# A change to a kernel

A Trainium2 kernel in raw Bass. Each change is traced through the code before it is run; then its result is given, and at the end why.

## The kernel

This version passes the check below. Parts that the changes do not touch are left out, as marked.

~~~python
import concourse.bass as bass
from concourse import mybir
F32 = mybir.dt.float32
BF16 = mybir.dt.bfloat16
F32R = mybir.dt.float32r
ALU = mybir.AluOpType
ACT = mybir.ActivationFunctionType
AX = mybir.AxisListType.X
P = 128
C = 256
CT = C // P
NB, T = 4, 256
TOK = NB * T
TT = TOK // P
HALF = 512
NH = TOK // HALF
# ... lines 17 to 21 left out
def half(h):
    return slice(h * HALF, (h + 1) * HALF)
def tile(i, n=P):
    return slice(i * n, (i + 1) * n)
def flat(a):
    return a.rearrange("p a b -> p (a b)")
class Steps:
    def __init__(self, nc, name):
        self.sem, self.n = nc.alloc_semaphore(name), 0
    def tick(self):
        self.n += 1
        return self.n
class Signal:
    def __init__(self, sem, base=0):
        self.sem, self.base, self.total = sem, base, base
    def up(self, n=1):
        self.total += n
        return self.sem
    def at(self, n):
        return self.sem, self.base + n
class Kernel:
    def __init__(self, nc, d, out):
        self.nc, self.d, self.out = nc, d, out
        self.base = (nc.sbuf_base + 63) // 64 * 64
# ... lines 46 to 52 stand in the diff
        self.ones = b("ones", [P, P])
        self.vecs = b("vecs", [P, d["vecs"].shape[1]])
        self.eps = b("eps", [P, 4])
        self.tf, self.gain = b("tf", [P, NB]), b("gain", [P, NB])
        self.decay = b("decay", [P, NCOND, CT, NB])
        self.factor_at = [self.base + i * 4 * CT * TOK for i in range(3)]
        self.factors = [b(f"factor{i}", [P, CT, TOK]) for i in range(3)]
        self.low = self.base
        self.kv, self.kvg = b("side", [P, CT, TOK]), b("side_gain", [P, CT, TOK])
        self.ek, self.ekv = b("ek", [P, CT, TOK]), b("ekv", [P, CT, TOK])
        first = self.base
        self.m_cond = b("cond", [P, NB, d["cond"].shape[1]])
        self.at(first)
        self.euk = b("wkv_euk", [P, TOK])
        self.nf, self.df = b("wkv_nf", [P, TOK]), b("wkv_df", [P, TOK])
        self.nb = [b(f"wkv_nb{i}", [P, TOK]) for i in range(2)]
        self.db = [b(f"wkv_db{i}", [P, TOK]) for i in range(2)]
        self.high = self.base
    def buf(self, name, shape, dt=F32):
# ... lines 72 to 74 left out
        a = self.nc.alloc_sbuf_tensor_at(name, shape, dt, offset=self.base)
        self.base += (size + 31) // 32 * 32
        return a
    def at(self, base):
        self.base = base
# ... lines 80 to 87 left out
    def vcol(self, name, n=0):
        at = self.d["vec_offsets"][name] + n
        return self.vecs[:, at:at + 1]
    def eps_col(self, v):
        return self.eps[:, EPS[v]:EPS[v] + 1]
    def v_tick(self):
        return self.v_steps.tick()
    def a_tick(self):
        return self.a_steps.tick()
# ... lines 97 to 100 left out
def mm(e, out, pairs, start=True, stop=True):
    last = None
    for n, (lhs, rhs) in enumerate(pairs):
        last = e.matmul(out, lhs, rhs, start=start and n == 0, stop=stop and n == len(pairs) - 1, skip_group_check=True)
    return last
# ... lines 106 to 108 left out
def wkv_vector(k, e, jobs):
    for at, (l, ct) in enumerate(jobs):
# ... lines 111 to 114 left out
        e.tensor_scalar(k.euk[:, :], k.kv[:, ct, :], k.vcol("cond_u", l * CT + ct), 30.0, ALU.add, ALU.min).then_inc(k["wkv_exponent"].up(), 1)
        yield
        for b in range(NB):
            dec = k.decay[:, l, ct, b:b + 1]
            now, later = slice(b * T, (b + 1) * T), slice(b * T + 1, (b + 1) * T)
            for x, before, behind in ((k.ekv, k.nf, nb), (k.ek, k.df, db)):
                xs = x[:, ct, now]
                e.tensor_tensor_scan(before[:, later], xs[:, 0:T - 1], dec.to_broadcast([P, T - 1]), 0.0, ALU.add, ALU.mult).then_inc(k.v_steps.sem, 1)
                k.v_tick()
                yield
                e.tensor_tensor_scan(behind[:, now][:, ::-1], dec.to_broadcast([P, T]), xs[:, ::-1], 0.0, ALU.mult, ALU.add).then_inc(k.v_steps.sem, 1)
# ... lines 126 to 142 left out
        e.tensor_tensor(k.euk[:, :], k.euk[:, :], k.kvg[:, ct, :], ALU.mult).then_inc(k.v_steps.sem, 1)
# ... lines 144 to 155 left out
def wkv_finish(k, e, job):
    l, ct = job
# ... lines 158 to 160 left out
    e.tensor_tensor(k.factors[SLOT[l]][:, ct, :], k.nb[j % 2][:, :], k.db[j % 2][:, :], ALU.mult).then_inc(k["factor_ready"].up(), 1)
def wkv_scalar(k, e, jobs):
    for l, ct in jobs:
# ... lines 164 to 166 left out
        e.activation(k.euk[:, :], k.euk[:, :], ACT.Exp).then_inc(k["wkv_euk"].up(), 1)
# ... lines 168 to 170 left out
        e.activation(db[:, :], db[:, :], ACT.Ln).then_inc(k.a_steps.sem, 1)
        e.wait_ge(k.a_steps.sem, k.a_tick())
        e.activation(db[:, :], db[:, :], ACT.Exp, scale=-1.0).then_inc(k["wkv_inverse"].up(), 1)
# ... lines 174 to 180 left out
def condition_scalar(k, e, l):
    for ct in range(CT):
        e.activation(k.XC[:, ct, :], k.XT[:, ct, :], ACT.Sigmoid).then_inc(k["sigmoid"].up(), 1)
def condition_vector(k, e, l):
    e.wait_ge(*k["factor_ready"].at(2 * l + 2))
    for ct in range(CT):
        e.wait_ge(*k["sigmoid"].at(2 * l + ct + 1))
        e.tensor_tensor(k.XC[:, ct, :], k.XC[:, ct, :], k.factors[SLOT[l]][:, ct, :], ALU.mult).then_inc(k["conditioned"].up(), 1)
# ... lines 189 to 191 left out
def norm_scalar(k, e, n, src, sq, rs, eps, first=None):
    tiles = NORM_TILES[n]
    for ct in range(tiles):
        if first is not None:
            e.wait_ge(*first[0].at(first[1] + ct))
        e.activation(sq[:, ct, :], src[:, ct, :], ACT.Square).then_inc(k["squares"].up(), 1)
    for h in range(NH):
        e.wait_ge(*k["square_sums"].at(2 * n + h + 1))
        e.activation(rs[:, half(h)], k.banks[h][:, :], ACT.Ln, scale=1.0 / C, bias=k.eps_col(eps)).then_inc(k.a_steps.sem, 1)
        e.wait_ge(k.a_steps.sem, k.a_tick())
        e.activation(rs[:, half(h)], rs[:, half(h)], ACT.Exp, scale=-0.5).then_inc(k["inverse_root"].up(), 1)
def norm_tensor(k, e, n, sq):
    e.wait_ge(*k["squares"].at(squares_before(n + 1)))
    for h in range(NH):
        mm(e, k.banks[h][:, :], [(k.ones[:, :], sq[:, ct, half(h)]) for ct in range(NORM_TILES[n])]).then_inc(k["square_sums"].up(), 1)
def norm_vector(k, e, n, src, rs, wname, dst):
    e.wait_ge(*k["inverse_root"].at(2 * n + 2))
    for ct in range(NORM_TILES[n]):
        e.scalar_tensor_tensor(dst[:, ct, :], src[:, ct, :], k.vcol(wname, ct), rs[:, :], ALU.mult, ALU.mult).then_inc(k["normed"].up(), 1)
def project_tensor(k, e, w, kt, src, bank0, done):
    for ct in range(CT):
        for h in range(NH):
            mm(e, k.banks[bank0 + ct * NH + h][:, :], [(w[:, n, tile(ct)], src[:, n, half(h)]) for n in range(kt)]).then_inc(done.up(), 1)
def project_vector(k, e, bank0, done, n0=0, add=None):
    for ct in range(CT):
        for h in range(NH):
            o = k.XT[:, ct, half(h)]
            e.wait_ge(*done.at(n0 + ct * NH + h + 1))
            e.tensor_tensor(o, o, k.banks[bank0 + ct * NH + h][:, :], ALU.add).then_inc(k.v_steps.sem, 1)
            n = k.v_tick()
            if add is not None:
                e.wait_ge(k.v_steps.sem, n)
                e.tensor_tensor(o, o, add[:, ct, half(h)], ALU.add)
def start_sync(k, e):
# ... lines 226 to 229 left out
    e.dma_start(k.ident[:, :], d["ident"]).then_inc(k["load_x"].up(16), 16)
# ... lines 231 to 239 left out
    for ct in range(CT):
# ... lines 241 to 258 left out
    for ct in range(CT):
# ... lines 260 to 271 left out
    e.activation(wv, wv, ACT.Exp, scale=-1.0).then_inc(k["decay_exp"].up(), 1)
    for ct in range(CT):
        e.wait_ge(*k["side_capped"].at(ct + 1))
        e.activation(k.ek[:, ct, :], k.ek[:, ct, :], ACT.Exp).then_inc(k["side_exp"].up(), 1)
class Linear:
    PAIRS = [(b, t, jj) for b in range(NB) for t in range(4) for jj in range(2)]
    NPR = 3
    def __init__(self, k):
# ... lines 280 to 287 left out
        self.rs = b("l0_rs", [P, TOK])
        low = k.base
        self.sq = b("l0_sq", [P, CT, TOK])
# ... lines 291 to 382 left out
def linear_tensor(k, e):
    m, banks = k.linear, k.banks
# ... lines 385 to 391 left out
    for n in range(16):
        base, t = (0, n // 2) if n < 8 else (2 * C, n // 2 - 4)
# ... lines 394 to 403 left out
    for n in range(len(m.PAIRS) + 2):
# ... lines 405 to 416 left out
        if n >= 2:
            o = n - 2
            b, t, jj = m.PAIRS[o]
            bank = banks[6 + (o // 2) % 2]
# ... lines 421 to 441 left out
        last = e.transpose(k.banks[6 + tt // 4][0:n, tile(tt % 4)], src[:, tt, :], k.ident[:, :])
# ... lines 443 to 448 left out
        last = k.v_tick()
# ... lines 450 to 469 left out
class Top1:
    E, F = 8, 512
    FT = F // P
    SHARED = FT * NH
    UNITS = SHARED + E * FT * NH
    def __init__(self, k):
# ... lines 476 to 481 left out
        low = k.base
        self.rows, self.rowsb = b("m0_rows", [16, TOK]), b("m0_rowsb", [8, TOK], BF16)
# ... lines 484 to 508 left out
    m, banks = k.top1, k.banks
# ... lines 510 to 557 left out
    m, banks = k.top1, k.banks
# ... lines 559 to 608 left out
def top1_tensor(k, e):
    m, banks = k.top1, k.banks
# ... lines 611 to 626 left out
    for n in range(m.UNITS + 2):
# ... lines 628 to 642 left out
        if o >= 0:
# ... lines 644 to 649 left out
            for c in range(CT):
                if o < m.SHARED:
                    pairs = [(m.sd[:, o // 2, tile(c)], m.s[o % 4][:, :])]
                else:
                    pairs = split_pairs([[p[:, tile(c)] for p in m.wdsp[(o - m.SHARED) // 2 % m.FT]]], [[p[:, :] for p in m.h[o % 4]]])
                last = mm(e, banks[c * NH + h][:, :], pairs, start=o < 2, stop=o >= m.UNITS - 2)
            last.then_inc(k["m0_down"].up(), 1)
class Banded:
    NG, W = 16, 32
    NS, NPT = 5, 3
    PAIRS = [(tt, t, jj) for tt in range(TT) for t in range(4) for jj in range(2)]
    def __init__(self, k):
# ... lines 662 to 670 left out
        low = k.base
        self.xn, self.rs = b("b_xn", [P, CT, TOK]), b("b_rs", [P, TOK])
# ... lines 673 to 689 left out
    m, banks = k.banded, k.banks
# ... lines 691 to 710 left out
    last = len(m.PAIRS)
# ... lines 712 to 736 left out
def banded_scalar(k, e):
    m, banks = k.banded, k.banks
# ... lines 739 to 751 left out
    last = len(m.PAIRS)
    for n in range(last + 3):
        o = n - 3
        if 0 <= o < last:
            bank, p = banks[4 + o % 2], m.pt[o % m.NPT]
# ... lines 757 to 772 left out
def banded_tensor(k, e):
    m, banks = k.banded, k.banks
# ... lines 775 to 799 left out
    last = len(m.PAIRS)
    for n in range(last + 4):
        o = n - 3
        if 0 <= o < last:
            bank, s = banks[4 + o % 2], m.s[o % m.NS]
# ... lines 805 to 823 left out
        if 0 <= o < last:
            tt, t, jj = m.PAIRS[o]
            bank, p = banks[6 + (o // 2) % 2], m.pt[o % m.NPT]
# ... lines 827 to 839 left out
class Lora:
    E, F = 8, 896
    FT = F // P
    def __init__(self, k):
# ... lines 844 to 848 left out
        self.rows = b("r_rows", [18, TOK])
        self.a1, self.a3 = b("r_a1", [P, CT, C]), b("r_a3", [P, CT, C])
        self.sel, self.selx = b("r_sel", [18, 2, P]), b("r_selx", [18, 2, CT, P])
        low = k.base
# ... lines 853 to 856 left out
        after = k.base
# ... lines 858 to 884 left out
    m, banks, E = k.lora, k.banks, k.lora.E
# ... lines 886 to 960 left out
    m, banks = k.lora, k.banks
# ... lines 962 to 989 left out
        at = {u: n for n, u in enumerate(m.order())}
# ... lines 991 to 995 left out
def lora_tensor(k, e):
    m, banks, FT = k.lora, k.banks, k.lora.FT
# ... lines 998 to 1005 left out
    at = {u: n for n, u in enumerate(units)}
    for h in range(NH):
# ... lines 1008 to 1025 left out
        def low(ft, i):
            e.wait_ge(*k["r_weighted"].at(14 * h + at[ft, i] + 1))
            for c in range(CT):
                last = e.matmul(banks[4 + 2 * i + c][:, :], m.a2[:, ft, tile(c)], m.y[i][ft % 3][:, :], start=ft == 0, stop=ft == FT - 1, skip_group_check=True)
            last.then_inc(k["r_second"].up(), 1)
        for x, (ft, i) in enumerate(units):
# ... lines 1032 to 1037 left out
            for j, (w, lw) in enumerate(((m.w1, m.b1), (m.w3, m.b3))):
                pairs = [(lw[:, c, fs], m.am[i][j][:, c, :]) for c in range(CT)]
                if i == 0:
                    pairs = [(w[:, c, fs], k.XC[:, c, half(h)]) for c in range(CT)] + pairs
# ... lines 1042 to 1053 left out
class Grouped:
    D, KV, R = 128, 4, 4
    SC = float(128) ** -0.5
    NP = 5
    JOBS = [(hd, h) for hd in [4, 0, 1, 2, 3] for h in range(NH)]
    UNITS = [(b, hd) for b in range(NB) for hd in range(4)]
    def __init__(self, k):
# ... lines 1061 to 1066 left out
        self.q, self.v, self.th, self.rs = b("g_q", [P, R + 1, TOK]), b("g_v", [P, TT, D]), b("g_th", [P, R, TOK]), b("g_rs", [P, R + 1, TOK])
        self.mean, self.st = b("g_mean", [P, CT * (R + 1)]), b("g_st", [P, 3, 8])
        low = k.base
        self.sq = [b(f"g_sq{i}", [P, HALF]) for i in range(2)]
# ... lines 1071 to 1094 left out
    m, banks, R, D = k.grouped, k.banks, k.grouped.R, k.grouped.D
# ... lines 1096 to 1129 left out
        last = len(m.UNITS)
# ... lines 1131 to 1164 left out
    m, banks, R, D = k.grouped, k.banks, k.grouped.R, k.grouped.D
# ... lines 1166 to 1192 left out
        last = len(m.UNITS)
# ... lines 1194 to 1216 left out
def grouped_tensor(k, e):
    m, banks, R, D = k.grouped, k.banks, k.grouped.R, k.grouped.D
    e.wait_ge(*k["conditioned"].at(10))
    e.wait_ge(*k["load_g"].at(64))
    for g in range(m.KV):
# ... lines 1222 to 1253 left out
        last = len(m.UNITS)
        for n in range(last + 4):
# ... lines 1256 to 1272 left out
            if 0 <= o < last:
                b, hd = m.UNITS[o]
                p, bank = m.pt[o % 2], banks[5 + o % 3]
# ... lines 1276 to 1287 left out
class Quantised:
# ... lines 1289 to 1292 left out
    def __init__(self, k):
# ... lines 1294 to 1298 left out
        low = k.base
# ... lines 1300 to 1323 left out
def quantised_vector(k, e):
    m, banks, I = k.quantised, k.banks, k.quantised.I
    for o in range(m.OT + CT):
        up = o < m.OT
# ... lines 1328 to 1332 left out
        e.tensor_scalar(m.diag[:, :], k.ident[:, :], m.st[:, 0, o:o + 1], None, ALU.mult).then_inc(k["q_diag"].up(), 1)
# ... lines 1334 to 1367 left out
def quantised_scalar(k, e):
    m, banks, I = k.quantised, k.banks, k.quantised.I
    pb = [banks[6][:, :].bitcast(BF16), banks[7][:, :].bitcast(BF16)]
    for o in range(m.OT + CT):
        up = o < m.OT
        e.wait_ge(*k["q_scale"].at(o + 1))
        dst = m.s1b[:, tile(o)] if up else m.s2b[:, tile(o - m.OT)]
        e.copy(dst, banks[0][:, 0:P]).then_inc(k["q_scale_out"].up(), 1)
# ... lines 1376 to 1384 left out
    for n in range(TT + 4):
        tt = n
        if 0 <= tt < TT:
# ... lines 1388 to 1391 left out
            e.copy(m.xt[i][:, :], banks[4][:, 0:C]).then_inc(k["q_rows_out"].up(), 1)
        tt = n - 2
        if 0 <= tt < TT:
# ... lines 1395 to 1398 left out
            e.copy(flat(m.xqt[i][:, :, :]), pb[0][:, 0:C]).then_inc(k["q_xt_out"].up(), 1)
# ... lines 1400 to 1402 left out
            e.activation(m.tmp[i][:, :], m.g[i][:, 0:I], ACT.Silu).then_inc(k["q_silu"].up(), 1)
        tt = n - 4
        if 0 <= tt < TT:
# ... lines 1406 to 1409 left out
            e.copy(flat(m.hqt[i][:, 0:m.IT - 1, :]), pb[1][:, 0:(m.IT - 1) * P]).then_inc(k["q_ht_out"].up(), 1)
            e.copy(m.hqt[i][0:64, m.IT - 1, :], pb[1][0:64, (m.IT - 1) * P:m.IT * P]).then_inc(k["q_ht_out"].up(), 1)
def quantised_tensor(k, e):
    m, banks, I = k.quantised, k.banks, k.quantised.I
# ... lines 1414 to 1429 left out
    for n in range(TT + 5):
        tt = n - 5
        if 0 <= tt < TT:
# ... lines 1433 to 1436 left out
            for c in range(CT):
                last = e.transpose(banks[3][:, tile(c)], m.ob[i][:, tile(c)], k.ident[:, :])
            last.then_inc(k["q_back"].up(), 1)
        tt = n
        if 0 <= tt < TT:
            if tt:
                e.wait_ge(*k["q_rows_out"].at(tt))
            for c in range(CT):
                last = e.transpose(banks[4][:, tile(c)], k.XC[:, c, tile(tt)], k.ident[:, :])
            last.then_inc(k["q_rows"].up(), 1)
        tt = n - 2
        if 0 <= tt < TT:
# ... lines 1449 to 1456 left out
            for b, (c_, w) in enumerate(m.CHUNKS):
                if tt:
                    e.wait_ge(*k["q_up_out"].at(3 * (tt - 1) + b + 1))
                mm(e, banks[b][:, 0:w], [(m.xqt[i][:, c, :], m.w1t[:, c, c_:c_ + w]) for c in range(CT)]).then_inc(k["q_up"].up(), 1)
        tt = n - 4
        if 0 <= tt < TT:
            i = tt % 2
            e.wait_ge(*k["q_hidden"].at(tt + 1))
            if tt:
                e.wait_ge(*k["q_ht_out"].at(2 * tt))
            blocks = weight_blocks(I)
            for c, w in blocks:
                last = e.transpose(pb[1][0:w, tile(c)], m.hb[i][:, c * P:c * P + w], k.identb[:, :])
            last.then_inc(k["q_ht"].up(), 1)
            e.wait_ge(*k["q_ht_out"].at(2 * tt + 2))
            if tt:
# ... lines 1473 to 1713 stand in the diff
    SI = 2 * I
    SHARED = 3 * NH
    UNITS = SHARED + Q * NH
    def __init__(self, k):
        k.at(k.low)
        b, E = k.buf, self.E
        self.wr, self.srow, self.revi = b("e_wr", [P, CT, 2 * E]), b("e_row", [P, 2, E]), b("e_revi", [P, TT, E])
        self.sg, self.sd = b("e_sg", [P, CT, 2 * self.SI]), b("e_sd", [P, 3, C])
        self.rows, self.rows3 = b("e_rows", [E, TOK]), b("e_rows3", [96, TOK], BF16)
        self.lg = b("e_lg", [P, TT, 2 * E])
        self.pr, self.bi, self.hot, self.tk = [b(n, [P, TT, E]) for n in ("e_pr", "e_bi", "e_hot", "e_tk")]
        self.tmp, self.st, self.middle = b("e_tmp", [P, 2, TT, 16]), b("e_st", [P, TT]), b("e_middle", [E, TOK], BF16)
        self.wgu, self.wd = [b(f"e_wgu{j}", [P, CT, 2, P]) for j in range(4)], [b(f"e_wd{j}", [P, C]) for j in range(4)]
        self.wsp = [[b(f"e_wsp{j}{i}", [P, CT, 2, P], F32R) for i in range(2)] for j in range(2)]
        self.wdsp = [[b(f"e_wdsp{j}{i}", [P, C], F32R) for i in range(2)] for j in range(4)]
        self.xs = [b(f"e_xs{i}", [P, CT, TOK], F32R) for i in range(2)]
        self.sel, self.selb = [b(f"e_sel{j}", [96, P]) for j in range(4)], [b(f"e_selb{j}", [96, P], BF16) for j in range(2)]
        self.cf = [b(f"e_cf{j}", [P, HALF]) for j in range(4)]
        self.s = [b(f"e_s{i}", [P, HALF]) for i in range(4)]
        self.h = [[b(f"e_h{i}{j}", [P, HALF], F32R) for j in range(2)] for i in range(4)]
# ... lines 1734 to 1758 left out
def top4_vector(k, e):
    m, banks, E = k.top4, k.banks, k.top4.E
    pr, bi, hot, tk, st = m.pr[:, :, :], m.bi[:, :, :], m.hot[:, :, :], m.tk[:, :, :], m.st
    def bc(a):
        return a.unsqueeze(2).to_broadcast([P, TT, E])
    def rowb(n):
        return m.srow[:, n, :].unsqueeze(1).to_broadcast([P, TT, E])
# ... lines 1766 to 1768 left out
    for c in range(CT):
        e.wait_ge(*k["e_x_high"].at(c + 1))
        e.tensor_tensor(m.xs[1][:, c, :], k.XC[:, c, :], m.xs[0][:, c, :], ALU.subtract).then_inc(k["e_x_low"].up(), 1)
    e.wait_ge(*k["e_logits"].at(1))
    e.tensor_copy(flat(m.lg[:, :, :]), banks[0][:, 0:TT * 2 * E]).then_inc(k["e_logits_out"].up(), 1)
# ... lines 1774 to 1779 left out
    e.tensor_tensor(pr, pr, bc(st[:, :]), ALU.subtract).then_inc(k["e_shifted"].up(), 1)
# ... lines 1781 to 1803 left out
    e.tensor_tensor(r, r, m.rows3[0:E, :], ALU.subtract).then_inc(k.v_steps.sem, 1)
    settled()
    e.tensor_copy(m.middle[:, :], r).then_inc(k.v_steps.sem, 1)
    settled()
    e.tensor_copy(m.rows3[32:32 + E, :], m.middle[:, :])
    e.tensor_tensor(r, r, m.middle[:, :], ALU.subtract).then_inc(k.v_steps.sem, 1)
# ... lines 1810 to 1812 left out
    for n in range(m.UNITS + 1):
        x = n - 1 - m.SHARED
        if x >= 0:
            hi, lo = m.h[x % 4]
            e.wait_ge(*k["e_hidden_high"].at(x + 1))
            e.tensor_tensor(lo[:, :], m.s[(n - 1) % 4][:, :], hi[:, :], ALU.subtract).then_inc(k["e_hidden_low"].up(), 1)
        if n < m.UNITS:
            rows = m.shared_rows(n) if n < m.SHARED else P
            s = m.s[n % 4][0:rows, :]
            e.wait_ge(*k["e_gate"].at(n + 1))
            e.tensor_tensor(s, s, banks[5 + 2 * (n % 2)][0:rows, :], ALU.mult).then_inc(k["e_product"].up(), 1)
# ... lines 1824 to 1835 left out
def top4_split(k, e, q):
# ... lines 1837 to 1840 left out
    e.copy(m.wsp[q % 2][0][:, :, :, :], m.wgu[q % 4][:, :, :, :]).then_inc(k["e_weights_high"].up(), 1)
    if q >= 4:
        e.wait_ge(*k["e_down"].at(m.SHARED + 2 * (q - 4) + 2))
    e.copy(m.wdsp[q % 4][0][:, :], m.wd[q % 4][:, :]).then_inc(k["e_weights_high"].up(), 1)
def top4_scalar(k, e):
    m, banks, E = k.top4, k.banks, k.top4.E
    pr = m.pr[:, :, :]
    condition_scalar(k, e, 7)
    for c in range(CT):
        e.wait_ge(*k["conditioned"].at(15 + c))
        e.copy(m.xs[0][:, c, :], k.XC[:, c, :]).then_inc(k["e_x_high"].up(), 1)
    e.wait_ge(*k["e_logits_out"].at(1))
    e.activation(pr, m.lg[:, :, 0:E], ACT.Silu).then_inc(k["e_silu"].up(), 1)
    e.wait_ge(*k["e_raw"].at(1))
    e.activation(pr, pr, ACT.Abs).then_inc(k["e_abs"].up(), 1)
    e.wait_ge(*k["e_shifted"].at(1))
    e.activation(pr, pr, ACT.Exp).then_inc(k["e_exp"].up(), 1)
    top4_split(k, e, 0)
    def spread_out(n):
        x = n - m.SHARED
        if 0 <= x < m.UNITS - m.SHARED:
            e.wait_ge(*k["e_spread"].at(x + 1))
            if x >= 4:
                e.wait_ge(*k["e_masked"].at(x - 3))
            e.copy(m.cf[x % 4][:, :], banks[4 + 2 * (n % 2)][:, :]).then_inc(k["e_spread_out"].up(), 1)
    for n in range(m.UNITS + 1):
        x = n - 1 - m.SHARED
        if x >= 0:
# ... lines 1869 to 1871 left out
            e.copy(m.h[x % 4][0][:, :], m.s[(n - 1) % 4][:, :]).then_inc(k["e_hidden_high"].up(), 1)
        if n < m.UNITS:
            rows = m.shared_rows(n) if n < m.SHARED else P
# ... lines 1875 to 1881 left out
            e.activation(m.s[n % 4][0:rows, :], banks[4 + 2 * (n % 2)][0:rows, :], ACT.Silu).then_inc(k["e_gate"].up(), 1)
# ... lines 1883 to 1885 left out
def top4_pool(k, e):
    m = k.top4
    e.memset(m.rows3[:, :], 0.0).then_inc(k["e_zeroed"].up(), 1)
    for q in range(m.Q):
        e.wait_ge(*k["e_weights_high"].at(2 * q + 1))
        e.tensor_tensor(m.wsp[q % 2][1][:, :, :, :], m.wgu[q % 4][:, :, :, :], m.wsp[q % 2][0][:, :, :, :], ALU.subtract).then_inc(k["e_weights_low"].up(), 1)
        e.wait_ge(*k["e_weights_high"].at(2 * q + 2))
        e.tensor_tensor(m.wdsp[q % 4][1][:, :], m.wd[q % 4][:, :], m.wdsp[q % 4][0][:, :], ALU.subtract).then_inc(k["e_weights_low"].up(), 1)
def top4_tensor(k, e):
    m, banks = k.top4, k.banks
# ... lines 1896 to 1903 left out
    def spread(n):
        x = n - m.SHARED
        if 0 <= x < m.UNITS - m.SHARED:
            e.wait_ge(*k["e_picked"].at(x // 2 + 1))
            e.wait_ge(*k["e_product"].at(n - 1))
            mm(e, banks[4 + 2 * (n % 2)][:, :], [(m.selb[x // 2 % 2][:, :], m.rows3[:, half(x % 2)])]).then_inc(k["e_spread"].up(), 1)
    for n in range(m.UNITS + 2):
        if n < m.UNITS:
            gate, up, h = banks[4 + 2 * (n % 2)], banks[5 + 2 * (n % 2)], n % 2
            if n < m.SHARED:
                if n >= 2:
                    e.wait_ge(*k["e_product"].at(n - 1))
                f, rows, x = (n // 2) * P, m.shared_rows(n), [k.XC[:, c, half(h)] for c in range(CT)]
# ... lines 1917 to 1927 left out
        if o >= 0:
# ... lines 1929 to 1934 left out
            for c in range(CT):
                if o < m.SHARED:
                    rows = m.shared_rows(o)
                    pairs = [(m.sd[0:rows, o // 2, tile(c)], m.s[o % 4][0:rows, :])]
                else:
                    x = o - m.SHARED
                    pairs = split_pairs([[p[:, tile(c)] for p in m.wdsp[x // 2 % 4]]], [[p[:, :] for p in m.h[x % 4]]])
# ... lines 1942 to 1947 left out
    k.quantised, k.selective, k.top4 = Quantised(k), Selective(k), Top4(k)
# ... lines 1949 to 2042 left out
        for ct in range(2):
# ... lines 2044 to 2088 left out
    ofs, at = {}, 0
# ... lines 2090 to 2155 left out
~~~

## The check

Each version is built for the chip and then run in the instruction-level simulator with its race detector on. The run must end, and the outputs must be finite and agree with the reference within bounds. A version can fail by a data race, a semaphore race, a deadlock, NaN or inf, wrong values, a read of memory that it has not written, or a refusal by the build. The simulator fills memory that was never written with NaN and refuses most reads of bytes that still belong to an earlier tile.

## Change 1, to the kernel above

~~~diff
--- before.py
+++ after.py
@@ -46,7 +46,8 @@
         self.signals, self.spare = {}, []
         self.v_steps, self.a_steps = Steps(nc, "vector_steps"), Steps(nc, "scalar_steps")
         self.fences = nc.alloc_semaphore("stage_fence")
-        self.banks = [nc.alloc_psum_tensor(f"bank{i}", [P, 512], F32) for i in range(8)]
+        self.pairs = [nc.alloc_psum_tensor(f"bank{i}", [P, 2, 512], F32) for i in range(4)]
+        self.banks = [self.pairs[i // 2][:, i % 2, :] for i in range(8)]
         b = self.buf
         self.XT, self.XC = b("residual", [P, CT, TOK]), b("conditioned", [P, CT, TOK])
         self.ident, self.identb = b("ident", [P, P]), b("identb", [P, P], BF16)
@@ -1473,241 +1474,312 @@
                 e.wait_ge(*k["q_scaled"].at(tt))
             mm(e, banks[7][:, 0:C], [(m.hqt[i][0:w, c, :], m.w2t[0:w, c, :]) for c, w in blocks]).then_inc(k["q_down"].up(), 1)
 class Selective:
-    EI, N, ET, GN = 512, 16, 4, 4
-    NG = N // GN
-    NBU, NDA = 4, 3
-    GROUPS = [(h, gn) for h in range(NH) for gn in range(4)]
-    JOBS = [(j, et) for j in range(8) for et in range(4)]
+    EI, N, ET = 512, 16, 4
+    NP = 8
+    NBU = 4
+    JOBS = [(h, et, np) for h in range(NH) for et in range(4) for np in range(8)]
     def __init__(self, k):
-        b, ET, N, GN, EI = k.buf, self.ET, self.N, self.GN, self.EI
+        b, ET, N, EI = k.buf, self.ET, self.N, self.EI
         k.at(k.low)
         self.win, self.wsk, self.wout = b("s_win", [P, CT, EI]), b("s_wsk", [P, CT, EI]), b("s_wout", [P, ET, C])
         self.wd1, self.wd2, self.wbc = b("s_wd1", [P, ET, P]), b("s_wd2", [P, 1, EI]), b("s_wbc", [P, ET, 2 * N])
         self.an = b("s_an", [P, ET, N])
-        self.u, self.dl, self.y = [b(n, [P, ET, TOK]) for n in ("s_u", "s_dl", "s_y")]
+        self.u, self.dl, self.du, self.sp = [b(n, [P, ET, TOK]) for n in ("s_u", "s_dl", "s_du", "s_sp")]
+        self.y, self.sk = self.dl, self.sp
         self.bc3, self.pick3 = b("s_bc3", [6 * N, TOK], BF16), b("s_pick3", [6 * N, 2 * N], BF16)
-        low = k.base
-        self.sq, self.rs = b("s_sq", [P, CT, TOK]), b("s_rs", [P, TOK])
-        self.up = [b(f"s_up{i}", [P, NB, T + 3]) for i in range(2)]
-        self.r1 = b("s_r1", [P, TOK])
+        self.rs, self.r1 = b("s_rs", [P, TOK]), b("s_r1", [P, TOK])
         self.rest = [b(f"s_rest{i}", [2 * N, HALF]) for i in range(2)]
         self.middle = [b(f"s_middle{i}", [2 * N, HALF], BF16) for i in range(2)]
+        low = k.base
+        self.sq = b("s_sq", [P, CT, TOK])
+        self.up = [[b(f"s_up{h}{et}", [P, 2, T + 3]) for et in range(ET)] for h in range(NH)]
         k.at(low)
-        self.rep = [[b(f"s_rep{kind}{i}", [P, GN, HALF]) for i in range(2)] for kind in range(2)]
-        self.du = b("s_du", [P, ET, HALF])
-        self.da = [b(f"s_da{i}", [P, GN, HALF]) for i in range(self.NDA)]
-        self.bu = [b(f"s_bu{i}", [P, GN, HALF]) for i in range(self.NBU)]
-        k.at(low)
-        self.sk = [b(f"s_sk{i}", [P, HALF]) for i in range(2)]
+        self.rep = b("s_rep", [P, N, HALF])
+        k.at(max(k.base, low + 2 * 4 * TOK + 8 * 2080))
+        self.bu = [b(f"s_bu{i}", [P, 2, HALF]) for i in range(self.NBU)]
 def selective_sync(k, e):
     m, d = k.selective, k.d
     e.dma_start(m.win[:, :, :], d["s_win"]).then_inc(k["load_s_in"].up(16), 16)
     for a, name in ((m.wd1, "s_wd1"), (m.wd2, "s_wd2"), (m.an, "s_alog"), (m.wbc, "s_wbc"), (m.wsk, "s_wskip"), (m.wout, "s_wout")):
         e.dma_start(a[:, :, :], d[name]).then_inc(k["load_s"].up(16), 16)
+def selective_conv(k, e, h, et):
+    m = k.selective
+    up, n = m.up[h][et], 4 * (4 * h + et)
+    uo = m.u[:, et, half(h)].rearrange("p (b t) -> p b t", b=2)
+    e.wait_ge(*k["s_in_out"].at(4 * h + et + 1))
+    e.wait_ge(*k["s_padded"].at(8))
+    e.tensor_scalar(uo, up[:, :, 0:T], k.vcol("s_conv", et * 4), k.vcol("s_conv_b", et), ALU.mult, ALU.add).then_inc(k["s_conv"].up(), 1)
+    for j in range(1, 4):
+        e.wait_ge(*k["s_conv"].at(n + j))
+        e.scalar_tensor_tensor(uo, up[:, :, j:j + T], k.vcol("s_conv", et * 4 + j), uo, ALU.mult, ALU.add).then_inc(k["s_conv"].up(), 1)
+def selective_rows(k, e, h):
+    m, N = k.selective, k.selective.N
+    bank, rest, middle = k.banks[4 + 2 * h][0:2 * N, :], m.rest[h][:, :], m.middle[h][:, :]
+    e.wait_ge(*k["s_bc"].at(h + 1))
+    e.wait_ge(*k["s_picks"].at(3))
+    e.tensor_copy(m.bc3[0:2 * N, half(h)], bank).then_inc(k.v_steps.sem, 1)
+    e.wait_ge(k.v_steps.sem, k.v_tick())
+    e.tensor_tensor(rest, bank, m.bc3[0:2 * N, half(h)], ALU.subtract).then_inc(k.v_steps.sem, 1)
+    e.wait_ge(k.v_steps.sem, k.v_tick())
+    e.tensor_copy(middle, rest).then_inc(k.v_steps.sem, 1)
+    e.wait_ge(k.v_steps.sem, k.v_tick())
+    e.tensor_tensor(rest, rest, middle, ALU.subtract).then_inc(k.v_steps.sem, 1)
+    e.tensor_copy(m.bc3[2 * N:4 * N, half(h)], middle)
+    e.wait_ge(k.v_steps.sem, k.v_tick())
+    e.tensor_copy(m.bc3[4 * N:6 * N, half(h)], rest).then_inc(k["s_rows_ready"].up(), 1)
+def selective_positive(k, e, h):
+    m = k.selective
+    for et in range(m.ET):
+        bank = k.banks[5 - et % 2 if h else et]
+        e.wait_ge(*k["s_abs"].at(4 * h + et + 1))
+        e.tensor_scalar(m.dl[:, et, half(h)], bank[:, :], k.vcol("s_bd2", et), 0.0, ALU.add, ALU.max).then_inc(k["s_positive"].up(), 1)
+def selective_output(k, e, n):
+    m, (h, et) = k.selective, divmod(n, 4)
+    o = m.y[:, et, half(h)]
+    e.wait_ge(*k["s_sum"].at(8 * n + 8))
+    e.scalar_tensor_tensor(o, m.u[:, et, half(h)], k.vcol("s_wd", et), k.banks[6][:, :], ALU.mult, ALU.add).then_inc(k["s_outputs"].up(), 1)
+def selective_gate(k, e, n):
+    m, (h, et) = k.selective, divmod(n, 4)
+    o = m.y[:, et, half(h)]
+    e.wait_ge(*k["s_outputs"].at(n + 1))
+    e.wait_ge(*k["s_skip_gate"].at(h + 1))
+    e.tensor_tensor(o, o, m.sk[:, et, half(h)], ALU.mult).then_inc(k["s_gated"].up(), 1)
+def selective_add(k, e, h, ct):
+    o = k.XT[:, ct, half(h)]
+    e.wait_ge(*k["s_final"].at(2 * h + ct + 1))
+    e.tensor_tensor(o, o, k.banks[4 if h and ct else 7][:, :], ALU.add).then_inc(k["s_added"].up(), 1)
 def selective_vector(k, e):
     m, banks, N, ET = k.selective, k.banks, k.selective.N, k.selective.ET
     condition_vector(k, e, 6)
-    for i in range(2):
-        e.memset(m.up[i][:, :, 0:3], 0.0).then_inc(k["s_padded"].up(), 1)
+    for h in range(NH):
+        for et in range(ET):
+            e.memset(m.up[h][et][:, :, 0:3], 0.0).then_inc(k["s_padded"].up(), 1)
     for i in range(3):
         e.tensor_copy(m.pick3[2 * N * i:2 * N * (i + 1), :], k.ident[0:2 * N, 0:2 * N]).then_inc(k["s_picks"].up(), 1)
     norm_vector(k, e, 4, k.XC, m.rs, "s_norm", k.XC)
     for et in range(ET):
-        up = m.up[et % 2]
-        uo = m.u[:, et, :].rearrange("p (b t) -> p b t", b=NB)
-        e.wait_ge(*k["s_in_out"].at(2 * et + 2))
-        e.wait_ge(*k["s_padded"].at(2))
-        e.tensor_scalar(uo, up[:, :, 0:T], k.vcol("s_conv", et * 4), k.vcol("s_conv_b", et), ALU.mult, ALU.add).then_inc(k["s_conv"].up(), 1)
-        for j in range(1, 4):
-            e.wait_ge(*k["s_conv"].at(4 * et + j))
-            e.scalar_tensor_tensor(uo, up[:, :, j:j + T], k.vcol("s_conv", et * 4 + j), uo, ALU.mult, ALU.add).then_inc(k["s_conv"].up(), 1)
-    for h in range(NH):
-        bank, rest, middle = banks[6 + h][0:2 * N, :], m.rest[h][:, :], m.middle[h][:, :]
-        e.wait_ge(*k["s_low"].at(2 * h + 2))
-        e.tensor_copy(m.bc3[0:2 * N, half(h)], bank).then_inc(k.v_steps.sem, 1)
-        e.wait_ge(k.v_steps.sem, k.v_tick())
-        e.tensor_tensor(rest, bank, m.bc3[0:2 * N, half(h)], ALU.subtract).then_inc(k.v_steps.sem, 1)
-        e.wait_ge(k.v_steps.sem, k.v_tick())
-        e.tensor_copy(middle, rest).then_inc(k.v_steps.sem, 1)
-        e.wait_ge(k.v_steps.sem, k.v_tick())
-        e.tensor_tensor(rest, rest, middle, ALU.subtract).then_inc(k.v_steps.sem, 1)
-        e.tensor_copy(m.bc3[2 * N:4 * N, half(h)], middle)
-        e.wait_ge(k.v_steps.sem, k.v_tick())
-        e.tensor_copy(m.bc3[4 * N:6 * N, half(h)], rest).then_inc(k["s_rows_ready"].up(), 1)
-    for n in range(ET * NH):
-        et, h = n // NH, n % NH
-        e.wait_ge(*k["s_abs"].at(n + 1))
-        e.tensor_scalar(m.dl[:, et, half(h)], banks[n % 4][:, :], k.vcol("s_bd2", et), 0.0, ALU.add, ALU.max).then_inc(k["s_positive"].up(), 1)
+        selective_conv(k, e, 0, et)
+    selective_conv(k, e, 1, 0)
+    selective_conv(k, e, 1, 1)
+    selective_positive(k, e, 0)
+    selective_rows(k, e, 0)
+    selective_conv(k, e, 1, 2)
+    selective_conv(k, e, 1, 3)
     e.wait_ge(*k["s_rates"].at(1))
     e.tensor_scalar(m.an[:, :, :], m.an[:, :, :], -1.0, None, ALU.mult).then_inc(k["s_rates_ready"].up(), 1)
-    e.wait_ge(*k["s_positive"].at(ET * NH))
-    for h in range(NH):
-        e.wait_ge(*k["s_log"].at(h + 1))
-        e.tensor_tensor(m.dl[:, :, half(h)], m.dl[:, :, half(h)], m.y[:, :, half(h)], ALU.add).then_inc(k["s_delta"].up(), 1)
+    e.wait_ge(*k["s_positive"].at(4))
+    for b in range(4):
+        e.memset(banks[b][:, :].rearrange("p (b t) -> p b t", t=T)[:, :, 0:1], 0.0).then_inc(k["s_resets"].up(), 1)
+    e.wait_ge(*k["s_log"].at(1))
+    e.tensor_tensor(m.dl[:, :, half(0)], m.dl[:, :, half(0)], m.sp[:, :, half(0)], ALU.add).then_inc(k["s_delta"].up(), 1)
+    e.wait_ge(*k["s_delta"].at(1))
+    for et in range(ET):
+        e.tensor_tensor(m.du[:, et, half(0)], m.dl[:, et, half(0)], m.u[:, et, half(0)], ALU.mult).then_inc(k["s_du"].up(), 1)
+    e.wait_ge(*k["s_resets"].at(4))
     last = len(m.JOBS)
-    for n in range(last + 2):
-        if n < last and n % 16 == 0:
-            h = n // 16
-            e.wait_ge(*k["s_delta"].at(h + 1))
-            if h:
-                e.wait_ge(*k["s_input"].at(16 * h))
-            e.tensor_tensor(m.du[:, :, :], m.dl[:, :, half(h)], m.u[:, :, half(h)], ALU.mult).then_inc(k["s_du"].up(), 1)
-        o = n - 2
-        if o >= 0:
-            j, et = m.JOBS[o]
-            h, gn = m.GROUPS[j]
-            a, b = m.da[o % m.NDA], m.bu[o % m.NBU]
-            e.wait_ge(*k["s_decay"].at(4 * o + 4))
-            e.memset(a[:, :, :].rearrange("p n (b t) -> p (n b) t", t=T)[:, :, 0:1], 0.0).then_inc(k.v_steps.sem, 1)
-            e.wait_ge(k.v_steps.sem, k.v_tick())
-            e.wait_ge(*k["s_input"].at(o + 1))
-            e.tensor_tensor_scan(flat(b[:, :, :]), flat(a[:, :, :]), flat(b[:, :, :]), 0.0, ALU.mult, ALU.add).then_inc(k["s_scanned"].up(), 1)
-            e.wait_ge(*k["s_scanned"].at(o + 1))
-            e.wait_ge(*k["s_rep1"].at(4 * j + 4))
-            e.tensor_tensor(b[:, :, :], b[:, :, :], m.rep[1][j % 2][:, :, :], ALU.mult).then_inc(k["s_weighted"].up(), 1)
-            if gn == m.NG - 1 and et == ET - 1:
-                for et in range(ET):
-                    e.wait_ge(*k["s_sum"].at(16 * h + 12 + et + 1))
-                    e.scalar_tensor_tensor(m.y[:, et, half(h)], m.u[:, et, half(h)], k.vcol("s_wd", et), banks[4 + et][:, :], ALU.mult, ALU.add).then_inc(k["s_outputs"].up(), 1)
-    e.wait_ge(*k["s_outputs"].at(8))
-    for n in range(ET * NH):
-        o = m.y[:, n // NH, half(n % NH)]
-        e.wait_ge(*k["s_skip_gate"].at(n + 1))
-        e.tensor_tensor(o, o, m.sk[n % 2][:, :], ALU.mult).then_inc(k["s_gated"].up(), 1)
-    project_vector(k, e, 4, k["s_final"])
+    for n in range(last + 1):
+        if n < last:
+            b = flat(m.bu[n % m.NBU][:, :, :])
+            e.wait_ge(*k["s_decay"].at(2 * n + 2))
+            e.wait_ge(*k["s_input"].at(n + 1))
+            e.tensor_tensor_scan(b, flat(k.pairs[n % 2][:, :, :]), b, 0.0, ALU.mult, ALU.add).then_inc(k["s_scanned"].up(), 1)
+        if n == 1:
+            selective_positive(k, e, 1)
+            selective_rows(k, e, 1)
+        if n >= 1:
+            b = flat(m.bu[(n - 1) % m.NBU][:, :, :])
+            e.wait_ge(*k["s_scanned"].at(n))
+            e.wait_ge(*k["s_spread_c"].at(n))
+            e.tensor_tensor(b, b, flat(k.pairs[2][:, :, :]), ALU.mult).then_inc(k["s_weighted"].up(), 1)
+        if n > 1 and n % 8 == 1 and n < last:
+            selective_output(k, e, n // 8 - 1)
+            if n > 33:
+                selective_gate(k, e, n // 8 - 1)
+        if n in (28, 30, 32, 34):
+            selective_gate(k, e, (n - 28) // 2)
+        if n in (37, 39):
+            selective_add(k, e, 0, (n - 37) // 2)
+    selective_output(k, e, 7)
+    selective_gate(k, e, 7)
+    for ct in range(CT):
+        selective_add(k, e, 1, ct)
 def selective_scalar(k, e):
     m, banks, ET = k.selective, k.banks, k.selective.ET
     condition_scalar(k, e, 6)
     norm_scalar(k, e, 4, k.XC, m.sq, m.rs, 1e-5, (k["conditioned"], 13))
+    def silu(h, et):
+        e.wait_ge(*k["s_conv"].at(4 * (4 * h + et) + 4))
+        e.activation(m.u[:, et, half(h)], m.u[:, et, half(h)], ACT.Silu).then_inc(k["s_u"].up(), 1)
+    def delta(h):
+        e.wait_ge(*k["s_low"].at(h + 1))
+        e.copy(m.r1[:, half(h)], banks[5 if h else 0][:, :]).then_inc(k["s_low_out"].up(), 1)
+        for et in range(ET):
+            e.wait_ge(*k["s_raw"].at(4 * h + et + 1))
+            e.activation(m.sp[:, et, half(h)], banks[5 - et % 2 if h else et][:, :], ACT.Abs, bias=k.vcol("s_bd2", et)).then_inc(k["s_abs"].up(), 1)
+    def softplus(h):
+        e.wait_ge(*k["s_abs"].at(4 * h + 4))
+        e.activation(m.sp[:, :, half(h)], m.sp[:, :, half(h)], ACT.Exp, scale=-1.0).then_inc(k.a_steps.sem, 1)
+        e.wait_ge(k.a_steps.sem, k.a_tick())
+        e.activation(m.sp[:, :, half(h)], m.sp[:, :, half(h)], ACT.Ln, bias=k.eps_col(1.0)).then_inc(k["s_log"].up(), 1)
+    def spread_out(r):
+        if r >= 16:
+            e.wait_ge(*k["s_input"].at(24 + (r - 16) // 2 + 1))
+        e.wait_ge(*k["s_spread_b"].at(r + 1))
+        e.copy(m.rep[:, r % 16, :], banks[7][:, :]).then_inc(k["s_rep"].up(), 1)
+    for h in range(NH):
+        for et in range(ET):
+            e.wait_ge(*k["s_in"].at(4 * h + et + 1))
+            e.copy(m.up[h][et][:, :, 3:T + 3], banks[4 * h + et][:, :].rearrange("p (b t) -> p b t", b=2)).then_inc(k["s_in_out"].up(), 1)
     for et in range(ET):
-        for h in range(NH):
-            n = 2 * et + h
-            e.wait_ge(*k["s_in"].at(n + 1))
-            if et >= 2:
-                e.wait_ge(*k["s_conv"].at(4 * (et - 2) + 4))
-            e.copy(m.up[et % 2][:, 2 * h:2 * h + 2, 3:T + 3], banks[n % 4][:, :].rearrange("p (b t) -> p b t", b=2)).then_inc(k["s_in_out"].up(), 1)
-        if et:
-            e.wait_ge(*k["s_conv"].at(4 * et))
-            e.activation(m.u[:, et - 1, :], m.u[:, et - 1, :], ACT.Silu).then_inc(k["s_u"].up(), 1)
-    e.wait_ge(*k["s_conv"].at(4 * ET))
-    e.activation(m.u[:, ET - 1, :], m.u[:, ET - 1, :], ACT.Silu).then_inc(k["s_u"].up(), 1)
-    for h in range(NH):
-        e.wait_ge(*k["s_low"].at(2 * h + 1))
-        e.copy(m.r1[:, half(h)], banks[4 + h][:, :]).then_inc(k["s_low_out"].up(), 1)
-    for n in range(ET * NH):
-        et, h = n // NH, n % NH
-        e.wait_ge(*k["s_raw"].at(n + 1))
-        e.activation(m.y[:, et, half(h)], banks[n % 4][:, :], ACT.Abs, bias=k.vcol("s_bd2", et)).then_inc(k["s_abs"].up(), 1)
-    e.wait_ge(*k["s_abs"].at(ET * NH))
-    e.activation(m.y[:, :, :], m.y[:, :, :], ACT.Exp, scale=-1.0).then_inc(k.a_steps.sem, 1)
-    n = k.a_tick()
+        silu(0, et)
+    delta(0)
+    silu(1, 0)
+    silu(1, 1)
     e.wait_ge(*k["load_s"].at(96))
     e.activation(m.an[:, :, :], m.an[:, :, :], ACT.Exp).then_inc(k["s_rates"].up(), 1)
-    e.wait_ge(k.a_steps.sem, n)
-    for h in range(NH):
-        e.activation(m.y[:, :, half(h)], m.y[:, :, half(h)], ACT.Ln, bias=k.eps_col(1.0)).then_inc(k["s_log"].up(), 1)
-    def spread_out(kind, j, n):
-        r = 4 * j + n
-        if j < len(m.GROUPS):
-            e.wait_ge(*k[f"s_spread{kind}"].at(r + 1))
-            if j >= 2:
-                e.wait_ge(*(k["s_weighted"] if kind else k["s_input"]).at(4 * (j - 1)))
-            e.copy(m.rep[kind][j % 2][:, n, :], banks[2 * kind + n % 2][:, :]).then_inc(k[f"s_rep{kind}"].up(), 1)
-    for kind in range(2):
-        for n in range(4):
-            spread_out(kind, 0, n)
-    last = len(m.JOBS)
+    softplus(0)
+    silu(1, 2)
+    silu(1, 3)
+    for r in range(8):
+        spread_out(r)
     e.wait_ge(*k["s_rates_ready"].at(1))
-    for n in range(last + 2):
-        if n < last:
-            j, et = m.JOBS[n]
-            h, gn = m.GROUPS[j]
+    for n, (h, et, np) in enumerate(m.JOBS):
+        if et == 0 and np == 0:
             e.wait_ge(*k["s_delta"].at(h + 1))
-            if n >= m.NDA:
-                e.wait_ge(*k["s_scanned"].at(n - m.NDA + 1))
-            for i in range(m.GN):
-                e.activation(m.da[n % m.NDA][:, i, :], m.dl[:, et, half(h)], ACT.Exp, scale=m.an[:, et, gn * m.GN + i:gn * m.GN + i + 1]).then_inc(k["s_decay"].up(), 1)
-            spread_out(0, j + 1, et)
         if n >= 2:
-            j, et = m.JOBS[n - 2]
-            spread_out(1, j + 1, et)
-    e.wait_ge(*k["s_input"].at(last))
-    for n in range(ET * NH):
-        e.wait_ge(*k["s_skip"].at(n + 1))
-        if n >= 2:
-            e.wait_ge(*k["s_gated"].at(n - 1))
-        e.activation(m.sk[n % 2][:, :], banks[n % 4][:, :], ACT.Silu).then_inc(k["s_skip_gate"].up(), 1)
+            e.wait_ge(*k["s_scanned"].at(n - 1))
+        for i in range(2):
+            x = 2 * np + i
+            e.activation(banks[2 * (n % 2) + i][:, :].rearrange("p (b t) -> p b t", t=T)[:, :, 1:T],
+                         m.dl[:, et, half(h)].rearrange("p (b t) -> p b t", t=T)[:, :, 1:T], ACT.Exp,
+                         scale=m.an[:, et, x:x + 1]).then_inc(k["s_decay"].up(), 1)
+        if n == 1:
+            delta(1)
+        if n == 4:
+            softplus(1)
+        if 1 <= n < 5:
+            spread_out(2 * n + 6)
+            spread_out(2 * n + 7)
+        if 19 <= n < 27:
+            h_, et_ = divmod(n - 19, 4)
+            e.wait_ge(*k["s_skip"].at(n - 18))
+            e.wait_ge(*k["s_delta"].at(2))
+            e.copy(m.sk[:, et_, half(h_)], banks[7][:, :]).then_inc(k["s_skip_out"].up(), 1)
+        if n in (23, 27):
+            h_ = (n - 23) // 4
+            e.wait_ge(*k["s_skip_out"].at(4 * h_ + 4))
+            e.activation(m.sk[:, :, half(h_)], m.sk[:, :, half(h_)], ACT.Silu).then_inc(k["s_skip_gate"].up(), 1)
+        if 27 <= n < 35:
+            spread_out(2 * (n - 27) + 16)
+            spread_out(2 * (n - 27) + 17)
 def selective_pool(k, e):
     m = k.selective
-    for n, (j, et) in enumerate(m.JOBS):
-        h, gn = m.GROUPS[j]
-        e.wait_ge(*k["s_du"].at(h + 1))
-        e.wait_ge(*k["s_rep0"].at(4 * j + 4))
+    for n, (h, et, np) in enumerate(m.JOBS):
+        if n == 16:
+            e.wait_ge(*k["s_log"].at(2))
+            e.wait_ge(*k["s_positive"].at(8))
+            e.tensor_tensor(m.dl[:, :, half(1)], m.dl[:, :, half(1)], m.sp[:, :, half(1)], ALU.add).then_inc(k["s_delta"].up(), 1)
+            e.wait_ge(*k["s_delta"].at(2))
+            for x in range(m.ET):
+                e.tensor_tensor(m.du[:, x, half(1)], m.dl[:, x, half(1)], m.u[:, x, half(1)], ALU.mult).then_inc(k["s_du"].up(), 1)
+        e.wait_ge(*k["s_du"].at(4 * h + et + 1))
+        e.wait_ge(*k["s_rep"].at(16 * h + 2 * np + 2))
         if n >= m.NBU:
             e.wait_ge(*k["s_sum"].at(n - m.NBU + 1))
-        e.tensor_tensor(m.bu[n % m.NBU][:, :, :], m.rep[0][j % 2][:, :, :], m.du[:, et, :].unsqueeze(1).to_broadcast([P, m.GN, HALF]), ALU.mult).then_inc(k["s_input"].up(), 1)
+        e.tensor_tensor(m.bu[n % m.NBU][:, :, :], m.rep[:, 2 * np:2 * np + 2, :],
+                        m.du[:, et, half(h)].unsqueeze(1).to_broadcast([P, 2, HALF]), ALU.mult).then_inc(k["s_input"].up(), 1)
 def selective_tensor(k, e):
     m, banks, ET, N = k.selective, k.banks, k.selective.ET, k.selective.N
+    def spread_b(r):
+        if r >= 16:
+            e.wait_ge(*k["s_skip_out"].at(8))
+            e.wait_ge(*k["s_rows_ready"].at(2))
+        if r:
+            e.wait_ge(*k["s_rep"].at(r))
+        x = r % 16
+        mm(e, banks[7][:, :], [(m.pick3[:, x:x + 1].to_broadcast([6 * N, P]), m.bc3[:, half(r // 16)])]).then_inc(k["s_spread_b"].up(), 1)
+    def spread_c(n):
+        h, et, np = m.JOBS[n]
+        for i in range(2):
+            x = N + 2 * np + i
+            last = e.matmul(banks[4 + i][:, :], m.pick3[:, x:x + 1].to_broadcast([6 * N, P]), m.bc3[:, half(h)], start=True, stop=True, skip_group_check=True)
+        last.then_inc(k["s_spread_c"].up(), 1)
+    def low(h):
+        e.wait_ge(*k["s_u"].at(4 * h + 4))
+        mm(e, banks[5 if h else 0][:, :], [(m.wd1[:, x, :], m.u[:, x, half(h)]) for x in range(ET)]).then_inc(k["s_low"].up(), 1)
+    def rows(h):
+        mm(e, banks[4 + 2 * h][0:2 * N, :], [(m.wbc[:, x, :], m.u[:, x, half(h)]) for x in range(ET)]).then_inc(k["s_bc"].up(), 1)
+    def raw(h):
+        e.wait_ge(*k["s_low_out"].at(h + 1))
+        for et in range(ET):
+            if h and et >= 2:
+                e.wait_ge(*k["s_positive"].at(4 + et - 1))
+            mm(e, banks[5 - et % 2 if h else et][:, :], [(m.wd2[:, 0, tile(et)], m.r1[:, half(h)])]).then_inc(k["s_raw"].up(), 1)
+    def project(h, ct):
+        mm(e, banks[4 if h and ct else 7][:, :], [(m.wout[:, x, tile(ct)], m.y[:, x, half(h)]) for x in range(ET)]).then_inc(k["s_final"].up(), 1)
     norm_tensor(k, e, 4, m.sq)
     e.wait_ge(*k["load_s_in"].at(16))
     e.wait_ge(*k["normed"].at(sum(NORM_TILES)))
-    for n in range(ET * NH):
-        et, h = n // NH, n % NH
-        if n >= 4:
-            e.wait_ge(*k["s_in_out"].at(n - 3))
-        mm(e, banks[n % 4][:, :], [(m.win[:, c, tile(et)], k.XC[:, c, half(h)]) for c in range(CT)]).then_inc(k["s_in"].up(), 1)
+    for h in range(NH):
+        for et in range(ET):
+            mm(e, banks[4 * h + et][:, :], [(m.win[:, c, tile(et)], k.XC[:, c, half(h)]) for c in range(CT)]).then_inc(k["s_in"].up(), 1)
     e.wait_ge(*k["load_s"].at(96))
-    e.wait_ge(*k["s_u"].at(ET))
-    for h in range(NH):
-        mm(e, banks[4 + h][:, :], [(m.wd1[:, x, :], m.u[:, x, half(h)]) for x in range(ET)]).then_inc(k["s_low"].up(), 1)
-        mm(e, banks[6 + h][0:2 * N, :], [(m.wbc[:, x, :], m.u[:, x, half(h)]) for x in range(ET)]).then_inc(k["s_low"].up(), 1)
-    e.wait_ge(*k["s_in_out"].at(ET * NH))
-    for n in range(ET * NH):
-        et, h = n // NH, n % NH
-        e.wait_ge(*k["s_low_out"].at(h + 1))
-        if n >= 4:
-            e.wait_ge(*k["s_positive"].at(n - 3))
-        mm(e, banks[n % 4][:, :], [(m.wd2[:, 0, tile(et)], m.r1[:, half(h)])]).then_inc(k["s_raw"].up(), 1)
-    e.wait_ge(*k["s_picks"].at(3))
-    e.wait_ge(*k["s_rows_ready"].at(2))
-    e.wait_ge(*k["s_positive"].at(ET * NH))
-    def spread(kind, j, n):
-        r = 4 * j + n
-        if j < len(m.GROUPS):
-            h, gn = m.GROUPS[j]
-            row = kind * N + gn * m.GN + n
-            if r >= 2:
-                e.wait_ge(*k[f"s_rep{kind}"].at(r - 1))
-            mm(e, banks[2 * kind + n % 2][:, :], [(m.pick3[:, row:row + 1].to_broadcast([6 * N, P]), m.bc3[:, half(h)])]).then_inc(k[f"s_spread{kind}"].up(), 1)
-    for kind in range(2):
-        for n in range(4):
-            spread(kind, 0, n)
+    e.wait_ge(*k["s_in_out"].at(8))
+    low(0)
+    raw(0)
+    rows(0)
+    e.wait_ge(*k["s_rows_ready"].at(1))
+    for r in range(8):
+        spread_b(r)
+    low(1)
+    rows(1)
+    raw(1)
     last = len(m.JOBS)
-    for n in range(last + 2):
+    for n in range(last + 1):
+        if n < 4:
+            spread_b(2 * n + 8)
+        if 17 <= n < 25:
+            h, et = divmod(n - 17, 4)
+            e.wait_ge(*k["s_rep"].at(16))
+            if n > 17:
+                e.wait_ge(*k["s_skip_out"].at(n - 17))
+            mm(e, banks[7][:, :], [(m.wsk[:, c, tile(et)], k.XC[:, c, half(h)]) for c in range(CT)]).then_inc(k["s_skip"].up(), 1)
+        if 25 <= n < 33:
+            spread_b(2 * (n - 25) + 16)
         if n < last:
-            j, et = m.JOBS[n]
-            spread(0, j + 1, et)
-        o = n - 2
-        if o >= 0:
-            j, et = m.JOBS[o]
-            h, gn = m.GROUPS[j]
-            spread(1, j + 1, et)
-            if h and gn == 0:
-                e.wait_ge(*k["s_outputs"].at(et + 1))
-            e.wait_ge(*k["s_weighted"].at(o + 1))
-            for i in range(m.GN):
-                summed = e.matmul(banks[4 + et][:, :], k.ident[:, :], m.bu[o % m.NBU][:, i, :], start=gn == 0 and i == 0,
-                                  stop=gn == m.NG - 1 and i == m.GN - 1, skip_group_check=True)
+            if n:
+                e.wait_ge(*k["s_weighted"].at(n))
+            else:
+                e.wait_ge(*k["s_positive"].at(8))
+            if n == 32:
+                e.wait_ge(*k["s_rows_ready"].at(2))
+            spread_c(n)
+        if n:
+            h, et, np = m.JOBS[n - 1]
+            e.wait_ge(*k["s_weighted"].at(n))
+            if np == 0 and n > 1:
+                e.wait_ge(*k["s_outputs"].at((n - 1) // 8))
+            elif n == 1:
+                e.wait_ge(*k["s_rows_ready"].at(2))
+            for i in range(2):
+                summed = e.matmul(banks[6][:, :], k.ident[:, :], m.bu[(n - 1) % m.NBU][:, i, :], start=np == 0 and i == 0,
+                                  stop=np == m.NP - 1 and i == 1, skip_group_check=True)
             summed.then_inc(k["s_sum"].up(), 1)
-    e.wait_ge(*k["s_rep0"].at(32))
-    e.wait_ge(*k["s_rep1"].at(32))
-    for n in range(ET * NH):
-        if n >= 4:
-            e.wait_ge(*k["s_skip_gate"].at(n - 3))
-        mm(e, banks[n % 4][:, :], [(m.wsk[:, c, tile(n // NH)], k.XC[:, c, half(n % NH)]) for c in range(CT)]).then_inc(k["s_skip"].up(), 1)
-    e.wait_ge(*k["s_outputs"].at(8))
+        if n < 4:
+            spread_b(2 * n + 9)
+        if 25 <= n < 33:
+            spread_b(2 * (n - 25) + 17)
+        if n in (36, 38):
+            ct = (n - 36) // 2
+            e.wait_ge(*k["s_gated"].at(4))
+            e.wait_ge(*k["s_rep"].at(32))
+            if ct:
+                e.wait_ge(*k["s_added"].at(1))
+            project(0, ct)
     e.wait_ge(*k["s_gated"].at(8))
-    project_tensor(k, e, m.wout, ET, m.y, 4, k["s_final"])
+    e.wait_ge(*k["s_added"].at(2))
+    for ct in range(CT):
+        project(1, ct)
 class Top4:
     E, I, K = 16, 176, 4
     Q = E * I // P
~~~

### Trace

1. Hunks in order.
- Banks: eight one-bank PSUM tensors become four `pairs` [P, 2, 512]; `banks[i]` becomes a view of `pairs[i // 2]`.
- `Selective.__init__`: JOBS is now 64 (h, et, np). `y` aliases `dl`, `sk` aliases `sp`, `rep` overlays `sq` and `up`, and there are four two-state `bu`.
- Sync: unchanged loads. New vector helpers cover conv, rows, positive, output, gate and add.
- Vector: per-half start, memsets of banks 0-3 (`s_resets`), a 64-job scan and weight loop.
- Scalar: decay goes to PSUM pairs 0/1; `delta`, `softplus`, `spread_out` and the skip copies sit inside the loop.
- Pool: second-half `s_delta` and `s_du`, then the input product.
- Tensor: `spread_b` and skip on bank 7, `spread_c` on banks 4/5, sums on bank 6, projections on 7 and 4.

2. Banks. `pairs` holds 4096 B per partition, four of them 16 KiB, the same total. Each `banks[i]` is a 2 KiB slice, so each matmul stays in one bank. The scan and the product each take one PSUM input plus SBUF `bu`, within the Trainium skill's PSUM page limit of one PSUM tensor input per VectorE instruction. Its advanced page also permits one instruction to read several banks. GpSimd touches only `dl`, `sp`, `du`, `u`, `rep`, `bu`, all SBUF.

3. Space. Weights 17152, four 16384 buffers, `bc3`/`pick3` 2112, and `rs`/`r1`/`rest`/`middle` 14336 give 99136 below `low`. Then `rep` 32768 (over 8192 + 16640) and `bu` 16384: 148288 B. The old layout took 68416 + 98304 = 166720 B, so it shrinks.

4. Does `rep` overwrite live `up`? `rep[:, 4..7, :]` covers low+8192 to low+16384, where `up[0][*]` lies. The scalar queue reaches `spread_out(0)` only after `silu(1, 3)`, which waits `s_conv` 32, the last conv. `sq` readers precede `normed`. Closed.

5. Start, banks. All eight banks take `s_in`; tensor waits `s_in_out` 8. `low(0)` uses bank 0; `raw(0)` waits `s_low_out` 1 and fills 0-3; `rows(0)` uses 4. `low(1)` uses 5, `rows(1)` 6. `raw(1)` uses 5, 4, 5, 4: et=0 after `s_low_out` 2, et=1 after the `s_rows_ready` 1 that preceded `spread_b(0)`, et=2 after `s_positive` 5, et=3 after `s_positive` 6. `positive` waits `s_abs`, so both readers have left.

6. Resets. Vector waits `s_positive` 4 and zeroes columns 0 and 256 of banks 0-3; decay writes only `1:T`, so the zeros last. Scalar names `s_delta`, not `s_resets`: can job 0's decay meet the memset in the same bank? The `s_delta` add comes later on the same VectorE queue, and the Trainium skill calls that queue strict FIFO with a pipeline flush between ops. The add also waits `s_log`. The zeros precede decay, and vector itself waits `s_resets` 4 before scanning.

7. Job 0 and 1, the likely deadlock. Scan 0 needs `s_decay` 2, `s_input` 1 (pool: `s_du` 1, `s_rep` 2; eight reps are ready). Scan 1 needs `s_decay` 4. Scalar then enters `delta(1)`, needing `s_low` 2 and `s_raw` 5-8; raw 7 and 8 need `s_positive` 5 and 6. Vector at n=1 runs `positive(1)` after scan 1, each after its abs, so they interleave. Then `selective_rows(1)` needs `s_bc` 2, issued before `raw(1)`. Only then does weighted 0 need `s_spread_c` 1, which needs `s_positive` 8. Bank 6's first sum waits `s_rows_ready` 2. No cycle.

8. Reps 8-15. Tensor n=0 issues 8, then 9 after `s_rep` 9; scalar n=1 copies both after `delta(1)`. Tensor n=1 issues 10 and 11, scalar n=2 copies. Scalar n=3 needs only tensor n=1, hence `s_weighted` 1. The last, 15, comes at tensor n=3 and scalar n=4. Pool job 7 needs 16. Progress holds.

9. Middle of the loop. Decay n waits `s_scanned` n-1, freeing pair n % 2. `spread_c(n)` waits `s_weighted` n. Pool waits `s_sum` n-3 for `bu[n % 4]`, written last by job n-4. At n=8 tensor sums job 7; vector n=9 runs output 0 on `s_sum` 8; tensor n=9 begins job 8 after `s_outputs` 1. Bank 6 holds one group at a time.

10. Does `y` over `dl` clobber decay input? Output 0 writes `dl[:, 0, half(0)]` at vector n=9, after scan 9 and so after `s_decay` 20; et=0 was read for jobs 0-7 only. For h=1 the same offset holds at 41. `du` is separate. `sk` over `sp`: the copies wait `s_delta` 2, after pool's read of half 1; vector's read of half 0 comes earlier. Closed.

11. Two engines raise `s_delta` and `s_du`. Can pool's 5-8 substitute for vector's 3 or 4? Pool at n=16 has waited `s_du` only to 2, but waits `s_positive` 8, raised by vector instructions behind all four `s_du` ones. For `s_delta`, vector waits 1 before raising `s_du`, which pool waited on. The increments are ordered.

12. Skip on bank 7. Tensor 17 waits `s_rep` 16; tensor n waits `s_skip_out` n-17, made in scalar n+1, which needs scan n-1; that needs `spread_c(n-2)`. At 25, `spread_b(16)` needs `s_skip_out` 8 from scalar 26, needing scan 24. `spread_b(17)` needs `s_rep` 17 from scalar 27, needing scan 25, which precedes weighted 24. No cycle.

13. Second-half reps. `spread_out(16 + 2k)` waits `s_input` 25+k, pool job 24+k, the last reader of that slot (et=3). Job 32 needs `s_rep` 18. The last, 31, is at tensor 32 and scalar 34.

14. Tail. Gates 0-3 run at 28, 30, 32, 34, output 3 at 33. Tensor 36 waits `s_gated` 4 and `s_rep` 32, projects into 7; vector 37 adds; tensor 38 waits `s_added` 1; vector 39 adds. Outputs 4-6 at 41, 49, 57 and 7 after the loop. The final projections wait `s_gated` 8 and `s_added` 2; bank 4's last reader is behind `s_gated` 8.

15. Stage hand-over lines are left out; the final adds raise `s_added` instead of `v_steps`, and the stage fence is not printed.

16. Values: pick columns x and N+x, resets at each 256 boundary, conv padding per batch and sums over 16 states match the old algorithm. No fault appears. The riskiest new access is decay into the banks just zeroed, closed by `e.wait_ge(*k["s_delta"].at(h + 1))`. The forecast is a pass, with some risk left in the shared semaphores and hand-over.

Verdict before the run: it passes the check (chance of passing: 82 in 100).

### Result

The version passed the check. It also gave the right result on a Trainium2 chip.

## Why change 1 passed

A near version deadlocked:

~~~text
DeadlockException: Deadlock detected!
simulate(): machine quiescent with 39 timeline(s) still parked — deadlock:
  core 0 I-12705: parked on SemWait { wait: SyncWait { sync_type: semaphore, id: 145, ant_name: Some("m0_gate"), wait_mode: sem_ge_imm, wait_value: Some(131), wait_reg: None }, receive_overhead_ns: 29 }
  core 0 I-13373: parked on SemWait { wait: SyncWait { sync_type: semaphore, id: 170, ant_name: Some("s_decay"), wait_mode: sem_ge_imm, wait_value: Some(4), wait_reg: None }, receive_overhead_ns: 11 }
[cut]
~~~

From that version to this one (the hunks that bear on the fault; 4 others are left out):

~~~diff
--- before.py
+++ after.py
@@ -1583,5 +1586,4 @@
         if n == 1:
             selective_positive(k, e, 1)
-        if n == 4:
             selective_rows(k, e, 1)
         if n >= 1:
@@ -1647,5 +1654,5 @@
                          m.dl[:, et, half(h)].rearrange("p (b t) -> p b t", t=T)[:, :, 1:T], ACT.Exp,
                          scale=m.an[:, et, x:x + 1]).then_inc(k["s_decay"].up(), 1)
-        if n == 0:
+        if n == 1:
             delta(1)
         if n == 4:
~~~

The easiest place to break is the handshake around `raw(1)`. It fills only banks 5 and 4, so its third product waits `s_positive` 5, which vector raises in `selective_positive(k, e, 1)`, after scan 1. Scan 1 waits `s_decay` 4, raised by scalar's job 1. Scalar must therefore issue job 1's decay before entering `delta(1)`, which waits for all four `s_raw`. `if n == 1:` followed by `delta(1)` does that.

The near version had `if n == 0:` there. `delta(1)` then waited for `s_raw` 7, `raw(1)` for `s_positive` 5, and vector for `s_decay` 4, which scalar had not reached. The message prints I-13373 parked on `s_decay` at wait value 4, which fits scan 1. The other cycle members come from the code. The `m0_gate` wait cannot be placed from the printed lines: `m0_` names belong to `Top1`, whose `UNITS` is 72, so a wait value of 131 may mean a semaphore reused under another signal's name.

Moving `selective_rows` from `n == 4` to `n == 1` removes a further cycle. At 4 it would stand behind scan 4, which needs `s_input` 5. Pool job 4 waits `s_sum` 1, and that sum waits `s_rows_ready` 2. That move was not run alone.

The rule is from the code: each engine issues in program order, so no wait may depend on a later instruction of its own queue.

The trace in hindsight. The forecast was right. Step 7 decided it, tracing `delta(1)`, `raw(1)`, `positive(1)` and scan 1.

Step 4: `low+16384, where up[0][*] lies` is short; four buffers of 2080 B end at low+16512. Step 8: `Scalar n=3 needs only tensor n=1` is false; its copies of 12 and 13 need tensor n=2, whose `spread_b(13)` follows `s_weighted` 2. Step 12: `needs spread_c(n-2)` is off by one; scan n-1 follows the product of job n-3, so `spread_c(n-3)`. None changes the outcome.

Step 6 leaned on the pipeline flush, which the Trainium skill's VectorE page says is no data-visibility fence. The pass shows that no race was reported there. Step 15 rested on left-out lines; the pass settles the hand-over for this check, and the reported chip run gave the right result.

To carry over. When a per-half start-up is folded into a software-pipelined loop over few banks, check on each engine's queue that the inserted block's waits do not depend on that same queue's next trip.
